# Gated-product phase: order of the late tiles, staging buffers for their factors, and the load and store schedule on the sync queue

A Trainium2 kernel in raw Bass, reviewed for correctness before it was run.

## The reference

~~~python
import numpy as np
import jax
import jax.numpy as jnp
def _softmax(x, axis=-1):
    return jax.nn.softmax(x, axis=axis)
def _gelu(x):
    return jax.nn.gelu(x, approximate=True)
def _silu(x):
    return jax.nn.silu(x)
def _sigmoid(x):
    return jax.nn.sigmoid(x)
def _layernorm(x, axis=-1, eps=1e-05):
    m = jnp.mean(x, axis=axis, keepdims=True)
    v = jnp.var(x, axis=axis, keepdims=True)
    return (x - m) / jnp.sqrt(v + eps)
def _scatter_add(tgt, idx, src, axis=0):
    return tgt.at[idx].add(src)
def _segment_sum(src, seg, n):
    return jax.ops.segment_sum(src, seg, n)
kernel_name = 'mk_adaln_ffn_d2_seqx_r8_e13ecf'
def setup_inputs(seed: int=0):
    np.random.seed(seed)
    _w = jnp.asarray
    def _rec_inputs():
        import jax
        import jax.numpy as jnp
        _rk = jax.random.key(seed)
        x = -0.000125 + 0.9999 * jax.random.normal(jax.random.fold_in(_rk, 1), (128, 32, 512), jnp.float32)
        _lenS = 32 - jax.random.randint(jax.random.fold_in(_rk, 7), (128,), 0, max(1, 32 // 4) + 1, jnp.int32)
        _lenS2 = 32 - jax.random.randint(jax.random.fold_in(_rk, 8), (128,), 0, max(1, 32 // 4) + 1, jnp.int32)
        cond_128 = 0.0061147 + 1.02565 * jax.random.normal(jax.random.fold_in(_rk, 11), (128, 128), jnp.float32)
        fside_S_0 = -0.022604 + 0.987366 * jax.random.normal(jax.random.fold_in(_rk, 12), (32,), jnp.float32)
        return (x, cond_128, fside_S_0)
    x, cond_128, fside_S_0 = _rec_inputs()
    def _L0_cond_setup():
        import jax, jax.numpy as jnp
        import numpy as np
        K = 8
        T = 1.0
        D_EMBD = 128
        IN_C = 32
        OUT_C = 32
        BS = 32
        H = 512
        HID = 128
        key = jax.random.key(seed)
        ks = jax.random.split(key, 10)
        s = lambda fan_in: 1.0 / np.sqrt(fan_in)
        return {'x': jax.random.normal(ks[0], (BS, IN_C, H), dtype=jnp.float32), 'embedding': jax.random.normal(ks[1], (BS, D_EMBD), dtype=jnp.float32), 'W0': jax.random.normal(ks[2], (D_EMBD, HID), dtype=jnp.float32) * s(D_EMBD), 'b0': jnp.zeros((HID,), dtype=jnp.float32), 'W1': jax.random.normal(ks[3], (HID, HID), dtype=jnp.float32) * s(HID), 'b1': jnp.zeros((HID,), dtype=jnp.float32), 'W2': jax.random.normal(ks[4], (HID, K), dtype=jnp.float32) * s(HID), 'b2': jnp.zeros((K,), dtype=jnp.float32), 'weight': jax.random.normal(ks[5], (K, OUT_C, IN_C, 1), dtype=jnp.float32) * s(IN_C), 'bias_k': jax.random.normal(ks[6], (K, OUT_C), dtype=jnp.float32) * 0.1}
    _L0_cond_all = _L0_cond_setup()
    _L0_cond_in = {k: v for k, v in _L0_cond_all.items() if k in ('W0', 'b0', 'W1', 'b1', 'W2', 'b2', 'weight', 'bias_k')}
    del _L0_cond_all
    def _L0_ffn_setup():
        import jax, jax.numpy as jnp
        import numpy as np
        LORA_R = 16
        SCALE = 16.0 / np.sqrt(16.0)
        NUM_EXPERTS = 4
        TOP_K = 2
        IN_F = 512
        OUT_F = 512
        key = jax.random.key(seed)
        k_x, k_a, k_b, k_r = jax.random.split(key, 4)
        x = jax.random.normal(k_x, (2, 256, IN_F), dtype=jnp.float32)
        A = jax.random.normal(k_a, (NUM_EXPERTS, LORA_R, IN_F), dtype=jnp.float32) * (1.0 / np.sqrt(IN_F))
        B = jax.random.normal(k_b, (NUM_EXPERTS, OUT_F, LORA_R), dtype=jnp.float32) * 0.02
        Wr = jax.random.normal(k_r, (NUM_EXPERTS, IN_F), dtype=jnp.float32) * 0.02
        return {'x': x, 'A': A, 'B': B, 'Wr': Wr}
    _L0_ffn_all = _L0_ffn_setup()
    _L0_ffn_in = {k: v for k, v in _L0_ffn_all.items() if k in ('A', 'B', 'Wr')}
    del _L0_ffn_all
    def _L1_cond_setup():
        import jax, jax.numpy as jnp
        import numpy as np
        from jax import lax
        N, C_IN, L = (32, 32, 512)
        C_OUT, K, GROUPS = (32, 9, 4)
        C_DIM, PAD, STRIDE = (128, 4, 1)
        key = jax.random.key(seed)
        k1, k2, k3, k4, k5 = jax.random.split(key, 5)
        x = jax.random.normal(k1, (N, C_IN, L), dtype=jnp.float32)
        c = jax.random.normal(k2, (N, C_DIM), dtype=jnp.float32)
        weight = jax.random.normal(k3, (C_OUT, C_IN // GROUPS, K), dtype=jnp.float32)
        c_weight = jax.random.normal(k4, (C_OUT, C_DIM), dtype=jnp.float32)
        bias = jax.random.normal(k5, (C_OUT,), dtype=jnp.float32)
        return {'x': x, 'c': c, 'weight': weight, 'c_weight': c_weight, 'bias': bias}
    _L1_cond_all = _L1_cond_setup()
    _L1_cond_in = {k: v for k, v in _L1_cond_all.items() if k in ('weight', 'c_weight')}
    del _L1_cond_all
    def _L1_ffn_setup():
        import jax, jax.numpy as jnp
        import numpy as np
        BLOCK = 32
        WBITS = 4
        ABITS = 16
        def _ste(x, dq):
            return x + jax.lax.stop_gradient(dq - x)
        def block_qdq_weight(w, block=BLOCK, bits=WBITS):
            out_f, in_f = w.shape
            wb = w.reshape(out_f, in_f // block, block)
            qmax = 2 ** (bits - 1) - 1
            scale = jnp.maximum(jnp.max(jnp.abs(wb), axis=-1, keepdims=True) / qmax, 1e-12)
            wq = jnp.clip(jnp.round(wb / scale), -qmax - 1, qmax) * scale
            return _ste(w, wq.reshape(out_f, in_f))
        def act_qdq(x, bits=ABITS):
            qmax = 2 ** bits - 1
            mn = jnp.minimum(jnp.min(x), 0.0)
            mx = jnp.maximum(jnp.max(x), 0.0)
            scale = jnp.maximum((mx - mn) / qmax, 1e-12)
            zp = jnp.clip(jnp.round(-mn / scale), 0, qmax)
            q = jnp.clip(jnp.round(x / scale) + zp, 0, qmax)
            return _ste(x, (q - zp) * scale)
        def fixed_qdq(x, scale, zp=0.0, bits=ABITS):
            qmax = 2 ** bits - 1
            q = jnp.clip(jnp.round(x / scale) + zp, 0, qmax)
            return _ste(x, (q - zp) * scale)
        key = jax.random.key(seed)
        k1, k2, k3, k4 = jax.random.split(key, 4)
        H, I = (512, 1376)
        x = jax.random.normal(k1, (2, 256, H), dtype=jnp.float32)
        w_gate = jax.random.normal(k2, (I, H), dtype=jnp.float32) * H ** (-0.5)
        w_up = jax.random.normal(k3, (I, H), dtype=jnp.float32) * H ** (-0.5)
        w_down = jax.random.normal(k4, (H, I), dtype=jnp.float32) * I ** (-0.5)
        return {'x': x, 'w_gate': w_gate, 'w_up': w_up, 'w_down': w_down}
    _L1_ffn_all = _L1_ffn_setup()
    _L1_ffn_in = {k: v for k, v in _L1_ffn_all.items() if k in ('w_gate', 'w_up', 'w_down')}
    del _L1_ffn_all
    return {'x': x, 'cond_128': cond_128, 'fside_S_0': fside_S_0, 'L0_cond_W0': _L0_cond_in['W0'], 'L0_cond_b0': _L0_cond_in['b0'], 'L0_cond_W1': _L0_cond_in['W1'], 'L0_cond_b1': _L0_cond_in['b1'], 'L0_cond_W2': _L0_cond_in['W2'], 'L0_cond_b2': _L0_cond_in['b2'], 'L0_cond_weight': _L0_cond_in['weight'], 'L0_cond_bias_k': _L0_cond_in['bias_k'], 'L0_ffn_A': _L0_ffn_in['A'], 'L0_ffn_B': _L0_ffn_in['B'], 'L0_ffn_Wr': _L0_ffn_in['Wr'], 'L1_cond_weight': _L1_cond_in['weight'], 'L1_cond_c_weight': _L1_cond_in['c_weight'], 'L1_ffn_w_gate': _L1_ffn_in['w_gate'], 'L1_ffn_w_up': _L1_ffn_in['w_up'], 'L1_ffn_w_down': _L1_ffn_in['w_down']}
def reference(x, cond_128, fside_S_0, L0_cond_W0, L0_cond_b0, L0_cond_W1, L0_cond_b1, L0_cond_W2, L0_cond_b2, L0_cond_weight, L0_cond_bias_k, L0_ffn_A, L0_ffn_B, L0_ffn_Wr, L1_cond_weight, L1_cond_c_weight, L1_ffn_w_gate, L1_ffn_w_up, L1_ffn_w_down):
    import jax
    import jax.numpy as jnp
    def _L0_cond_ref(x, embedding, W0, b0, W1, b1, W2, b2, weight, bias_k):
        import jax, jax.numpy as jnp
        import numpy as np
        K = 8
        T = 1.0
        D_EMBD = 128
        IN_C = 32
        OUT_C = 32
        BS = 32
        H = 512
        HID = 128
        h = jax.nn.gelu(embedding @ W0 + b0, approximate=False)
        h = jax.nn.gelu(h @ W1 + b1, approximate=False)
        att = jax.nn.softmax((h @ W2 + b2) / T, axis=-1)
        agg_w = jnp.einsum('bk,koi->boi', att, weight[..., 0])
        agg_b = att @ bias_k
        out = jnp.einsum('boi,bih->boh', agg_w, x) + agg_b[:, :, None]
        return out
    def _L0_ffn_ref(x, A, B, Wr):
        import jax, jax.numpy as jnp
        import numpy as np
        LORA_R = 16
        SCALE = 16.0 / np.sqrt(16.0)
        NUM_EXPERTS = 4
        TOP_K = 2
        IN_F = 512
        OUT_F = 512
        orig_shape = x.shape
        flat = x.reshape(-1, orig_shape[-1])
        logits = flat @ Wr.T
        topk_vals, topk_idx = jax.lax.top_k(logits, TOP_K)
        T = flat.shape[0]
        neg_inf = jnp.finfo(logits.dtype).min
        sparse = jnp.full_like(logits, neg_inf)
        rows = jnp.arange(T)[:, None]
        sparse = sparse.at[rows, topk_idx].set(topk_vals)
        gates = jax.nn.softmax(sparse, axis=-1)
        mid = jnp.einsum('tf,erf->ter', flat, A)
        all_deltas = jnp.einsum('ter,eor->teo', mid, B) * SCALE
        delta = jnp.sum(gates[:, :, None] * all_deltas, axis=1)
        return delta.reshape(*orig_shape[:-1], -1)
    def _L1_cond_ref(x, c, weight, c_weight, bias):
        import jax, jax.numpy as jnp
        import numpy as np
        from jax import lax
        N, C_IN, L = (32, 32, 512)
        C_OUT, K, GROUPS = (32, 9, 4)
        C_DIM, PAD, STRIDE = (128, 4, 1)
        out = lax.conv_general_dilated(x, weight, window_strides=(STRIDE,), padding=[(PAD, PAD)], dimension_numbers=('NCH', 'OIH', 'NCH'), feature_group_count=GROUPS)
        ctx = jnp.einsum('nd,od->no', c, c_weight)
        out = out + ctx[:, :, None] + bias[None, :, None]
        return out
    def _L1_ffn_ref(x, w_gate, w_up, w_down):
        import jax, jax.numpy as jnp
        import numpy as np
        BLOCK = 32
        WBITS = 4
        ABITS = 16
        def _ste(x, dq):
            return x + jax.lax.stop_gradient(dq - x)
        def block_qdq_weight(w, block=BLOCK, bits=WBITS):
            out_f, in_f = w.shape
            wb = w.reshape(out_f, in_f // block, block)
            qmax = 2 ** (bits - 1) - 1
            scale = jnp.maximum(jnp.max(jnp.abs(wb), axis=-1, keepdims=True) / qmax, 1e-12)
            wq = jnp.clip(jnp.round(wb / scale), -qmax - 1, qmax) * scale
            return _ste(w, wq.reshape(out_f, in_f))
        def act_qdq(x, bits=ABITS):
            qmax = 2 ** bits - 1
            mn = jnp.minimum(jnp.min(x), 0.0)
            mx = jnp.maximum(jnp.max(x), 0.0)
            scale = jnp.maximum((mx - mn) / qmax, 1e-12)
            zp = jnp.clip(jnp.round(-mn / scale), 0, qmax)
            q = jnp.clip(jnp.round(x / scale) + zp, 0, qmax)
            return _ste(x, (q - zp) * scale)
        def fixed_qdq(x, scale, zp=0.0, bits=ABITS):
            qmax = 2 ** bits - 1
            q = jnp.clip(jnp.round(x / scale) + zp, 0, qmax)
            return _ste(x, (q - zp) * scale)
        sigmoid_scale = 1.0 / 65536.0
        wg = block_qdq_weight(w_gate)
        wu = block_qdq_weight(w_up)
        wd = block_qdq_weight(w_down)
        xq = act_qdq(x)
        up = act_qdq(jnp.einsum('bsh,ih->bsi', xq, wu))
        gate = act_qdq(jnp.einsum('bsh,ih->bsi', xq, wg))
        sig = fixed_qdq(jax.nn.sigmoid(gate), sigmoid_scale)
        gate = act_qdq(gate * sig)
        o = act_qdq(gate * up)
        return jnp.einsum('bsi,hi->bsh', o, wd)
    x = x + _L0_ffn_ref(_L0_cond_ref(x, cond_128, L0_cond_W0, L0_cond_b0, L0_cond_W1, L0_cond_b1, L0_cond_W2, L0_cond_b2, L0_cond_weight, L0_cond_bias_k), L0_ffn_A, L0_ffn_B, L0_ffn_Wr)
    x = x + _L1_ffn_ref(_L1_cond_ref(x, cond_128, L1_cond_weight, L1_cond_c_weight, fside_S_0), L1_ffn_w_gate, L1_ffn_w_up, L1_ffn_w_down)
    return x
_drawn_inputs = setup_inputs
def setup_inputs(seed=0):
    import zlib
    import numpy as np
    out = dict(_drawn_inputs(seed))
    spreads = {'L0_cond_b0': (0.0, 2.0), 'L0_cond_b1': (0.0, 0.639), 'L0_cond_b2': (0.0, 0.73)}
    factors = {'L0_cond_bias_k': 5.676}
    for name, (base, spread) in spreads.items():
        noise = np.random.default_rng([zlib.crc32(name.encode()), seed]).standard_normal(out[name].shape)
        drawn = base * np.exp(spread * noise) if base else spread * noise
        out[name] = jnp.asarray(drawn.astype(out[name].dtype))
    for name, factor in factors.items():
        out[name] = (out[name] * factor).astype(out[name].dtype)
    return out
~~~

## The kernel before

This version passed the check below.

Parts that the change does not touch are left out, as marked.

~~~python
from contextlib import ExitStack
import numpy as np
import concourse.bass as bass
from concourse import mybir
ALU = mybir.AluOpType
ACT = mybir.ActivationFunctionType
AX = mybir.AxisListType
F32 = mybir.dt.float32
F16 = mybir.dt.float16
I32 = mybir.dt.int32
U16 = mybir.dt.uint16
RMAX = bass.bass_isa.ReduceOp.max
ds = bass.ds
P = 128
BATCH, CHAN, H = 128, 32, 512
TOK = BATCH * CHAN
TILES = TOK // P
BPT = P // CHAN
GT = 8
GROUPS = TILES // GT
SUP = 4
KTAP, PAD = 9, 4
KUP = 64.0
KT = H // P
EXP_N, TOPK, RANK, MIX_K = 4, 2, 16, 8
ER = EXP_N * RANK
AWN = ER + EXP_N
SCALE = 16.0 / 4.0
INNER = 1376
MT = -(-INNER // P)
INNER_P = MT * P
LAST = INNER - (MT - 1) * P
NC = 512
CHUNKS = TOK // NC
HALF = TOK // 2
SPILLED = 5
DC, DT = 256, 2
DCHUNKS = TOK // DC
CH = MT * DC
BLK = 32
NB = H // BLK
MAGIC = 1.5 * 2.0 ** 23
QMAX = 65535.0
WMAX = 7.0
TINY = 1e-12
WUP = 1024.0
VDN = 1.0 / 16.0
SIG_ONE = 65536.0
# ... lines 49 to 57 left out
C_ID, C_PICK, C_TILE, C_BEF, C_AFT, C_END = 0, P, 2 * P, 2 * P + TILES, 2 * P + TILES + 16, 2 * P + TILES + 32
PE_SETUP = ["condT", "awT", "bT", "mixT", "cwT", "h1", "h2", "logits", "attT", "aggb", "ctx", "attrep", "sumaw"]
EV_SETUP = ["id16", "condT", "awT", "bT", "mixT", "cwT", "negmax", "att", "attT", "aggb", "attexp", "attrep",
            "sumaw", "ctx"]
PE_AT = {n: i + 1 for i, n in enumerate(PE_SETUP)}
EV_AT = {n: i + 1 for i, n in enumerate(EV_SETUP)}
def pick1(ap, i):
    if isinstance(i, int):
        return ap[:, i]
# ... lines 67 to 88 left out
def build(nc, a, out):
    with ExitStack() as ctx:
        def sb(name, shape, dt):
            return ctx.enter_context(nc.sbuf_tensor("sb_" + name, shape, dt))
        def sem(name):
            return ctx.enter_context(nc.semaphore(name))
        def dram(name, shape):
            return nc.dram_tensor(name, shape, F32, kind="Internal").ap()
        KB = 1024
        WT = 8 * INNER_P * 2
        O_A, O_B, O_WG, O_WU = 0, 64 * KB, 128 * KB, 128 * KB + WT
# ... lines 100 to 121 left out
        PW = H + 2 * PAD
        xpair = [at(O_B + 32 * KB + i * GT * PW * 2, [GT, PW], F16) for i in range(2)]
        OWN = [slice(0, P // 2), slice(P // 2, P)]
# ... lines 125 to 181 left out
        def prep_buffers(region, o):
            return (view(region, o, [2, H], F32), view(region, o + 4 * KB, [2, H], F32),
                    view(region, o + 8 * KB, [2, 8 * P], F16), view(region, o + 12 * KB, [8, NB], F32))
        prep_a, prep_b = prep_buffers(wd_region, 0), prep_buffers(arena, O_A + 48 * KB)
# ... lines 186 to 191 left out
        ubuf = at(O_A, [2, TOK], F32)
        graw = at(O_A + 32 * KB, [2, HALF], F32)
        gq = at(O_A + 48 * KB, [1, HALF], U16)[:, 0]
        sq = at(O_A + 52 * KB, [1, HALF], U16)[:, 0]
        sig = at(O_A + 56 * KB, [1, HALF], F32)[:, 0]
        nv = at(O_WG, [2, HALF], F32)
        R_OFF = O_B
        R_END = R_OFF + (MT - SPILLED) * TOK * 4
        kept = at(R_OFF, [MT - SPILLED, TOK], F32)
        pin = at(O_A, [2, HALF], F32)
        uin = at(O_A + 16 * KB, [2, HALF], F32)
        pinb, uinb = (kept[:, i].rearrange("p (a b) -> p a b", a=2) for i in (1, 2))
        pin9 = kept[:, 3].rearrange("p (a b) -> p a b", a=2)
        prod = kept[:, 0].rearrange("p (a b) -> p a b", a=2)
        qg = at(O_A + 32 * KB, [2, HALF], U16)
        qu = at(O_A + 40 * KB, [2, HALF], U16)
        vg = at(O_A + 48 * KB, [1, HALF], F32)[:, 0]
        vu = (at(O_A + 56 * KB, [1, HALF], F32)[:, 0], at(R_END, [1, HALF], F32)[:, 0])
        assert R_END + HALF * 4 <= O_WU + WT
        o = O_A
        pd = at(o, [2, SPILLED * DC], F32)
        o += 2 * SPILLED * DC * 4
        qd = at(o, [1, CH], U16)[:, 0]
        o += CH * 2
# ... lines 216 to 246 left out
        bank = [ctx.enter_context(nc.psum_tensor(f"bank{i}", [P, 512], F32)) for i in range(8)]
        X, G, U, S, O = range(5)
        SC, INV, ZP, NSC, NINV, NZP = 0, 1, 2, 3, 4, 12
        def par(which, col):
            return rg[:, which, col:col + 1]
        x1d = dram("x1_rows", (TOK, H))
        gd = dram("gate_raw", (MT, P, TOK))
        ud = dram("up_raw", (MT - 2, P, TOK))
        sd = dram("gated_raw", (MT - 1, P, TOK))
        od = dram("product_raw", (SPILLED, P, TOK))
        s_load = sem("setup_loaded")
        s_wk = sem("conv_weights_loaded")
# ... lines 259 to 300 left out
        s_vma = sem("largest_gate_act")
        xq_q = sem("x_quantised")
        xq_v = sem("x_integer")
        xq_hi = sem("x_high")
        xq_lo = sem("x_low")
        xq_t = sem("x_turned")
        xq_ed = sem("x_turned_copied_dve")
        xq_ea = sem("x_turned_copied_act")
        g_mm = sem("gate_mm")
        g_ev = sem("gate_evacuated")
        g_st = [sem(f"gate_stored{i}") for i in range(2)]
        g_rd = sem("gate_reduced")
        u_mm = sem("up_mm")
        u_ev = sem("up_evacuated")
        u_st = [sem(f"up_stored{i}") for i in range(2)]
        u_rd = sem("up_reduced")
        s_gin = [sem(f"gate_loaded{i}") for i in range(2)]
        s_gq = sem("gate_quantised")
        s_nv = sem("gate_integer")
        s_sig = sem("sigmoid_done")
        s_sq = sem("sigmoid_quantised")
        s_pr = sem("gated_ready")
        s_pst = [sem(f"gated_stored{i}") for i in range(2)]
        s_p9 = sem("late_gate_product_loaded")
        s_pinb = [sem(f"first_product_inputs_loaded{i}") for i in range(2)]
        s_pin = [sem(f"product_inputs_loaded{i}") for i in range(2)]
        s_q2g = sem("product_gate_quantised")
        s_q2u = sem("product_up_quantised")
        s_vg2 = sem("product_gate_integer")
        s_vu2 = sem("product_up_integer")
        s_po = sem("product_ready")
        s_pos = [sem(f"product_stored{i}") for i in range(2)]
        s_din = [sem(f"down_input_loaded{i}") for i in range(2)]
        s_dq = sem("down_quantised")
        s_dv = sem("down_integer")
        s_dhi = sem("down_high")
        s_dlo = sem("down_low")
        s_dmm = sem("down_mm")
        s_dev = sem("down_evacuated")
        s_x1i = [sem(f"x1_loaded{i}") for i in range(2)]
        s_out = [sem(f"out_stored{i}") for i in range(2)]
        N_SMALL = 15
        N_UP = (MT // 2, (MT - 2) // 2)
        N_SLOT = ((MT + 1) // 2, MT // 2)
        U0, U1 = N_SLOT
        PAIR_AFTER = {5: 0, 6: 1}
        GATED_AFTER = 3
        TURN_AFTER = {t: 2 * (GROUPS - 1) + k for k, t in enumerate((0, 1, 2, 3, 5))}
        assert max(TURN_AFTER.values()) == MT - 1
        UNIT_AFTER = {5: 0, 7: 1}
        LAST_UNIT_AFTER = {2: 0, 4: 1}
        def settle_wait(eng, *waits):
            for s, v in waits:
                eng.wait_ge(s, v)
            eng.sem_inc(s_none, 1)
        MIX_STEPS = 14
        def mix(eng, E, pc, g):
            def part(k, dst, lo=0, n=P):
                rep = attrep[lo:lo + n, g * GT:(g + 1) * GT, k] if isinstance(g, int) else \
                    attrep[lo:lo + n, ds(g * GT, GT), k]
                s_ = [n, GT, CHAN]
                return E.tensor_tensor(dst, mixT[lo:lo + n, k].unsqueeze(1).broadcast_to(s_),
                                       rep.unsqueeze(2).broadcast_to(s_), ALU.mult)
            acc = mixacc[:, 0].rearrange("p (t o) -> p t o", t=GT)
            tmp = [mixtmp[:, j].rearrange("p (t o) -> p t o", t=GT) for j in range(2)]
            pc(part(0, acc))
            for k in range(1, MIX_K):
                pc.then(part(k, tmp[k % 2]))
                if k < MIX_K - 1:
                    pc(E.tensor_tensor(acc, acc, tmp[k % 2], ALU.add))
            pc.settle()
            if not isinstance(g, int):
                eng.wait_ge(s_y0, g * GT)
            for b in range(BPT):
                r = slice(CHAN * b, CHAN * (b + 1))
                E.tensor_tensor(mixbd[r, :, r], acc[r], tmp[(MIX_K - 1) % 2][r], ALU.add).then_inc(s_bd, 1)
# ... lines 377 to 379 left out
        def _(sp):
            def small(dst, src):
                sp.dma_start(dst, src).then_inc(s_load, 16)
            small(cst[:, :], a["consts"])
            small(cond, a["cond_128"])
# ... lines 385 to 410 left out
            rows = x1d.rearrange("(t p) h -> p t h", p=P)
            with sp.Fori(0, GROUPS - 1) as g:
                sp.wait_ge(s_y0, (g + 1) * GT)
                sp.dma_start(xin, x_v[:, ds((g + 1) * GT, GT), :]).then_inc(s_xin, 16)
# ... lines 415 to 419 left out
                for s in range(2):
                    settle_wait(sp, (wn_used[s], g + 2))
                    sp.dma_start(wn[:, s], wg_v[ds(g * 2 * P + (2 + s) * P, P), :]).then_inc(wn_in[s], 16)
            sp.wait_ge(s_x1, GROUPS * GT + 2)
# ... lines 424 to 434 left out
            def load_units(m):
                settle_wait(sp, (wn_used[0], m + U0 + 1))
                sp.dma_start(wn[:, 0], wu_v[ds(m * P, P), :]).then_inc(wn_in[0], 16)
                settle_wait(sp, (wn_used[1], m + U1 + 1))
                sp.dma_start(wn3[:, 1], wd_v[:, :, ds(m * P, P)]).then_inc(wn_in[1], 16)
            def load_last_units():
# ... lines 441 to 443 left out
                sp.dma_start(wn3[:, 1, :, 0:LAST], wd_v[:, :, (MT - 1) * P:INNER]).then_inc(wn_in[1], 16)
            gd_v, ud_v, sd_v, od_v = (t.rearrange("m p t -> p m t") for t in (gd, ud, sd, od))
            def store_gate(m, slot):
                sp.wait_ge(g_ev, (m + 1) * CHUNKS + 4)
                sp.dma_start(pick1(gd_v, m), gbuf[:, slot]).then_inc(g_st[slot], 16)
            load_units(0)
            store_gate(0, 0)
            with sp.Fori(0, (MT - 3) // 2) as i:
                for s in range(2):
                    load_units(i * 2 + s + 1)
# ... lines 454 to 458 left out
            def load_gate(m, half):
                sp.wait_ge(s_gq, m * 2 + half - 1)
                sp.dma_start(graw[:, half], pick1(gd_v, m)[:, half * HALF:(half + 1) * HALF])\
                    .then_inc(s_gin[half], 16)
            def store_gated(m, half):
                settle_wait(sp, (s_pr, m * 2 + half + 1))
                sp.dma_start(pick1(sd_v, m)[:, half * HALF:(half + 1) * HALF], nv[:, half]).then_inc(s_pst[half], 16)
            def store_up(m, slot):
                sp.wait_ge(u_ev, (m + 1) * CHUNKS + 4)
                sp.dma_start(pick1(ud_v, m), ubuf[:, 1 - slot]).then_inc(u_st[slot], 16)
            def up_step(m, slot):
                load_gate(m, 1)
# ... lines 471 to 476 left out
                sp.sem_inc(u_st[1 - s], 16)
                sp.sem_inc(s_pst[s], 16)
            for half in range(2):
                sp.dma_start(graw[:, half], gd_v[:, 0, half * HALF:(half + 1) * HALF]).then_inc(s_gin[half], 16)
            load_gate(1, 0)
            store_gated(0, 0)
            store_up(0, 0)
            with sp.Fori(0, (MT - 3) // 2) as i:
                for s in range(2):
                    up_step(i * 2 + s + 1, 1 - s)
            load_gate(MT - 2, 1)
            store_gated(MT - 3, 1)
            load_gate(MT - 1, 0)
            store_gated(MT - 2, 0)
            load_gate(MT - 1, 1)
            store_gated(MT - 2, 1)
            for s in range(2):
                sp.wait_ge(u_st[s], 16 + 16 * N_UP[s])
                sp.wait_ge(s_pst[s], 16 + 16 * (MT - 1))
                sp.sem_inc(s_pos[s], 16)
            sp.wait_ge(u_ev, MT * CHUNKS + 4)
            for half in range(2):
                sp.dma_start(pin9[:, half], sd_v[:, MT - 2, half * HALF:(half + 1) * HALF]).then_inc(s_p9, 16)
            def load_factor(src, m, half, dst, loaded):
                sp.dma_start(dst[:, half], pick1(src, m)[:, half * HALF:(half + 1) * HALF]).then_inc(loaded[half], 16)
            def load_factors(m, half, gate, up, loaded):
                load_factor(sd_v, m, half, gate, loaded)
                load_factor(ud_v, m, half, up, loaded)
            def store_product(m, half):
                settle_wait(sp, (s_po, (m + 2) * 2 + half + 3))
                sp.dma_start(pick1(od_v, m)[:, half * HALF:(half + 1) * HALF], prod[:, half])\
                    .then_inc(s_pos[half], 16)
            for half in range(2):
                load_factors(0, half, pinb, uinb, s_pinb)
            for half in range(2):
                sp.wait_ge(s_q2g, 1 + half)
                load_factor(ud_v, 1, half, uin, s_pin)
            for half in range(2):
                sp.wait_ge(s_q2g, 3 + half)
                load_factor(sd_v, 1, half, pin, s_pin)
            with sp.Fori(0, (SPILLED - 1) // 2) as i:
                for s in range(2):
                    m = i * 2 + s
                    for half in range(2):
                        settle_wait(sp, (s_q2g, m * 2 + half + 5))
                        load_factors(m + 2, half, *((pinb, uinb, s_pinb), (pin, uin, s_pin))[s])
                    for half in range(2):
                        store_product(m, half)
            for half in range(2):
                sp.wait_ge(s_q2g, (SPILLED + 1) * 2 + half + 1)
                load_factors(SPILLED + 1, half, pinb, uinb, s_pinb)
            for half in range(2):
                store_product(SPILLED - 1, half)
            for half in range(2):
                sp.wait_ge(s_q2g, (SPILLED + 2) * 2 + half + 1)
                load_factors(SPILLED + 2, half, pin, uin, s_pin)
            for half in range(2):
                sp.wait_ge(s_q2g, (SPILLED + 4) * 2 + half + 1)
                load_factors(SPILLED + 3, half, pin, uin, s_pin)
            out_v = out.rearrange("(t b) o h -> (b o) t h", b=BPT)
            def rows_of(v, c):
                return v[:, c * DT:(c + 1) * DT] if isinstance(c, int) else v[:, ds(c * DT, DT)]
            def load_chunk(c, slot):
                src = od_v[:, :, c * DC:(c + 1) * DC] if isinstance(c, int) else od_v[:, :, ds(c * DC, DC)]
                sp.dma_start(pd[:, slot].rearrange("p (m t) -> p m t", m=SPILLED), src).then_inc(s_din[slot], 16)
            def load_x1(c, slot):
                sp.dma_start(x1b[:, slot].rearrange("p (i h) -> p i h", i=DT), rows_of(rows, c))\
                    .then_inc(s_x1i[slot], 16)
            def store_out(c, slot):
                settle_wait(sp, (s_ob, c * DT + DT))
                sp.dma_start(rows_of(out_v, c), ob[:, slot].rearrange("p (i h) -> p i h", i=DT))\
                    .then_inc(s_out[slot], 16)
            sp.wait_ge(s_pos[0], 16 + 16 * SPILLED)
            sp.wait_ge(s_pos[1], 16 + 16 * SPILLED)
            sp.wait_ge(s_q2g, 2 * MT)
            for c in range(2):
                load_chunk(c, c)
            sp.wait_ge(s_par, 5)
            for c in range(2):
                sp.sem_inc(s_out[c], 16)
                load_x1(c, c)
            with sp.Fori(0, (DCHUNKS - 2) // 2) as i:
                for s in range(2):
                    settle_wait(sp, (s_dq, i * 4 + s * 2 + 1))
                    load_chunk(i * 2 + s + 2, s)
                    store_out(i * 2 + s, s)
# ... lines 563 to 568 left out
        def _(dve):
            ch = Chain(dve, dch)
            V = nc.vector
# ... lines 572 to 589 left out
            dve.sem_inc(s_sq, 1)
            dve.sem_inc(s_po, 2)
            dve.sem_inc(s_dv, 1)
            dve.sem_inc(s_dev, 4)
# ... lines 594 to 626 left out
            V.tensor_scalar(ctxcol[:, :], bank[2][:, 0:TILES], side, None, ALU.add).then_inc(s_ev, 1)
            def power_of_two(dst, src):
                V_i = src.bitcast(I32)
                ch.then(V.tensor_scalar(dst.bitcast(I32), V_i, 0x7F800000, None, ALU.bitwise_and))
            dve.wait_ge(s_wdn, 16)
            ch.then(V.tensor_reduce(dR[:, :], wdnat, AX.X, ALU.max, apply_absolute_value=True))
# ... lines 633 to 636 left out
            PREP_G, PREP_D = 11, 7
            def prep(buffers, u, slot, norm, clear=False, factor=None):
# ... lines 639 to 642 left out
                def b(v):
                    return v.unsqueeze(2).broadcast_to([P] + blocks)
                dve.wait_ge(wn_in[slot], (u + 1) * 16)
                ch.then(V.tensor_reduce(wsc[:, 0], w.rearrange("p (b k) -> p b k", k=BLK), AX.X, ALU.max,
# ... lines 647 to 700 left out
            Z_STEPS, G_STEPS = 2, 12
# ... lines 702 to 731 left out
            def add_delta(g):
# ... lines 733 to 736 left out
                for s in range(2):
                    settle_wait(dve, (s_hi0, g * 4 + s * 2 + 2))
                    ts = slice(s * SUP, (s + 1) * SUP)
                    for i in range(2):
                        V.tensor_tensor(xpair[i][OWN[1 - i], ts, PAD:PAD + H], xres[OWN[i], ts],
                                        xpair[i][OWN[i], ts, PAD:PAD + H], ALU.subtract).then_inc(s_lo0, 1)
            PARTS = ((0, 4), (4, 6), (6, GT))
# ... lines 744 to 756 left out
            PER = Z_STEPS + G_STEPS + 4 + 2 * PREP_G
# ... lines 758 to 774 left out
            def known_range(which, n, k=None, negated=()):
# ... lines 776 to 794 left out
                if k is not None:
                    ch.then(V.tensor_scalar(par(which, INV), par(which, INV), k, None, ALU.mult))
                for dst, src in negated:
                    ch.then(V.tensor_scalar(par(which, dst), par(which, src), -1.0, None, ALU.mult))
            known_range(X, len(PARTS) * GROUPS)
            dve.sem_inc(s_par, 1)
# ... lines 801 to 811 left out
            def x_copy(c):
                for t in range(3):
                    dve.wait_ge(xq_t, c * SUP + t + 1 + 2 * SUP)
                    tile = c * SUP + t
                    dst = xT[:, :, tile * P:(tile + 1) * P] if isinstance(c, int) else xT[:, :, ds(tile * P, P)]
                    src = bank[4 + t][:, :].bitcast(F16).rearrange("p (a b) -> p a b", a=8)
                    V.tensor_copy(dst, src).then_inc(xq_ed, 1)
            dve.wait_ge(s_x1o, 16 * GROUPS)
            dve.wait_ge(s_par, 1)
            x_integer(0, 0)
            x_low(0, 0)
            x_integer(1, 1)
            with dve.Fori(0, (CHUNKS - 2) // 2) as i:
                for s in range(2):
                    c = i * 2 + s + 1
# ... lines 827 to 832 left out
            def raw_range(m, half, buf, slot, ev, rd):
                dve.wait_ge(ev, m * CHUNKS + (half + 1) * CHUNKS // 2 + 4)
                col = m * 2 + half
                col = slice(col, col + 1) if isinstance(m, int) else ds(col, 1)
                v = buf[:, slot, half * HALF:(half + 1) * HALF]
                ch(V.tensor_reduce(st_hi[:, col], v, AX.X, ALU.max))
                last = V.tensor_reduce(st_lo[:, col], v, AX.X, ALU.min)
# ... lines 840 to 852 left out
            PER = 2 * (PREP_G + PREP_D + 3)
            with dve.Fori(0, (MT - 3) // 2) as i:
                ch.iteration(start, i, PER)
                for s in range(2):
# ... lines 857 to 873 left out
            def gated(m, half, beside=None, quantise=False):
# ... lines 875 to 878 left out
                if beside is not None:
                    m_up, half_up, place = beside
                    raw_range(m_up, half_up, ubuf, place, u_ev, u_rd)
                if quantise:
                    dve.wait_ge(s_sig, n + 1)
                    V.tensor_scalar(sq, sig, SIG_ONE, None, ALU.mult).then_inc(s_sq, 1)
                settle_wait(dve, (s_sq, n + 2))
                V.tensor_tensor_reduce(nv[:, half], nv[:, half], sq, 1.0, st2[:, 0:1], ALU.mult, ALU.max,
                                       st2[:, 0:1]).then_inc(s_pr, 1)
            gated(0, 0, (0, 0, 1))
            start = ch.start()
            with dve.Fori(0, (MT - 3) // 2) as i:
                ch.iteration(start, i, 6)
                for s in range(2):
# ... lines 893 to 909 left out
            dve.sem_inc(s_par, 1)
            def product(k, half, dst):
                n = k * 2 + half
                dve.wait_ge(s_q2g, n + 1)
                dve.wait_ge(s_po, n + 2)
                V.tensor_scalar(vg, qg[:, half], par(S, ZP), None, ALU.subtract).then_inc(s_vg2, 1)
                settle_wait(dve, (s_vg2, n + 1), (s_vu2, n + 1))
                V.tensor_tensor_reduce(dst, vg, vu[half], 1.0, st2[:, 1:2], ALU.mult, ALU.max,
                                       st2[:, 1:2]).then_inc(s_po, 1)
                dve.wait_ge(s_po, n + 3)
                col = slice(n, n + 1) if isinstance(n, int) else ds(n, 1)
                ch.then(V.tensor_reduce(st_lo[:, col], dst, AX.X, ALU.min))
            def keep(m, half):
                return pick1(kept, m - SPILLED)[:, half * HALF:(half + 1) * HALF]
            for k in range(2):
                for half in range(2):
                    product(k, half, keep(MT - 1 - k, half))
            start = ch.start()
            with dve.Fori(0, SPILLED) as m:
                ch.iteration(start, m, 2)
                for half in range(2):
                    settle_wait(dve, (s_pos[half], m * 16 + 16))
                    product(m + 2, half, prod[:, half])
            ch.end(start, SPILLED, 2)
            for half in range(2):
                dve.wait_ge(s_pos[half], 16 + 16 * SPILLED)
            for m in range(SPILLED, MT - 2):
                for half in range(2):
                    product(m + 2, half, keep(m, half))
            ch.then(V.tensor_tensor(vm[:, 3:4], par(S, SC), par(U, SC), ALU.mult))
            ch(V.tensor_reduce(st[:, O, 1:2], st_lo[:, 0:2 * MT], AX.X, ALU.min, negate=True))
            ch(V.tensor_scalar(st[:, O, 0:1], st2[:, 1:2], 1.0, None, ALU.mult))
            known_range(O, 0, k=vm[:, 3:4])
            dve.sem_inc(s_par, 1)
            def d_integer(c, s):
                settle_wait(dve, (s_dq, c * 2 + 2))
                dve.wait_ge(s_dhi, c + 1)
                V.tensor_scalar(vd, qd, par(O, ZP), VDN, ALU.subtract, ALU.mult).then_inc(s_dv, 1)
                dve.wait_ge(s_dhi, c + 2)
                dve.wait_ge(s_dmm, c * DT + DT)
                V.tensor_tensor(hd[:, s, CH:2 * CH], vd, hd[:, s, 0:CH], ALU.subtract).then_inc(s_dlo, 1)
            def d_out(c, s):
                for t in range(DT):
                    dve.wait_ge(s_dmm, c * DT + t + 1 + 2 * DT)
                    V.tensor_tensor(otmp[:, t % 2], bank[s * DT + t][:, :], rowv[:, :], ALU.mult).then_inc(s_dev, 1)
                    dve.wait_ge(s_dev, c * DT + t + 1 + 4)
                    V.tensor_tensor(ob[:, s, t * H:(t + 1) * H], otmp[:, t % 2], x1b[:, s, t * H:(t + 1) * H],
                                    ALU.add).then_inc(s_ob, 1)
            def d_room(pair, s):
                dve.wait_ge(s_x1i[s], pair * 16 + 16)
                dve.wait_ge(s_out[s], pair * 16 + 16)
            dve.wait_ge(s_par, 5)
            d_integer(0, 0)
# ... lines 963 to 966 left out
            ch.then(V.tensor_scalar(rowv[:, :], bank[7][:, :], par(O, SC), 1.0 / (WUP * VDN), ALU.mult, ALU.mult))
            with dve.Fori(0, (DCHUNKS - 2) // 2) as i:
                for s in range(2):
                    c = i * 2 + s
# ... lines 971 to 978 left out
        def _(act):
            A = nc.scalar
# ... lines 981 to 996 left out
            A.activation(expv, bank[7][:, 0:MIX_K], ACT.Exp, bias=smx[:, 0:1], accum_out=smx[:, 1:2])\
                .then_inc(s_act, 1)
            def copy_weights(u, slot, dst):
                settle_wait(act, (hl_turned[slot], u + 2))
                A.activation(dst, bank[4 + slot][:, :].bitcast(F16).rearrange("p (a b) -> p a b", a=8), ACT.Copy)\
                    .then_inc(wt_copied[slot], 1)
            def y0_out(g, between=None):
# ... lines 1004 to 1022 left out
            def conv_out(g, t):
                settle_wait(act, (s_cv, g * GT + t + 1))
                tile = g * GT + t
                bias = ctxcol[:, tile:tile + 1] if isinstance(g, int) else ctxcol[:, ds(tile, 1)]
                A.activation(pick1(y1, tile), bank[t % 2][:, :], ACT.Identity, bias=bias, scale=1.0 / KUP)\
                    .then_inc(s_cve, 1)
            act.wait_ge(s_ev, EV_AT["ctx"])
            y0_out(0)
            gates_exp(0)
            gmid_out(0)
            with act.Fori(0, GROUPS - 1) as g:
                for i in range(2):
                    x1_high(g, 0, i)
# ... lines 1036 to 1052 left out
            def x_quant(c):
                settle_wait(act, (xq_v, c + 1))
                v = y1[:, c * SUP:(c + 1) * SUP] if isinstance(c, int) else y1[:, ds(c * SUP, SUP)]
                A.activation(xq, v.rearrange("p a b -> p (a b)"), ACT.Identity, bias=par(X, ZP), scale=par(X, INV))\
# ... lines 1057 to 1061 left out
            def x_copy(c):
                settle_wait(act, (xq_t, c * SUP + SUP + 2 * SUP))
                tile = c * SUP + SUP - 1
                dst = xT[:, :, tile * P:(tile + 1) * P] if isinstance(c, int) else xT[:, :, ds(tile * P, P)]
                A.activation(dst, bank[7][:, :].bitcast(F16).rearrange("p (a b) -> p a b", a=8), ACT.Copy)\
                    .then_inc(xq_ea, 1)
            def first_gate_out(c, s):
                settle_wait(act, (g_mm, c + 1))
                dst = gbuf[:, 0, c * NC:(c + 1) * NC] if isinstance(c, int) else gbuf[:, 0, ds(c * NC, NC)]
                A.activation(dst, bank[s][:, :], ACT.Copy, scale=gS[:, 0:1]).then_inc(g_ev, 1)
            act.wait_ge(s_par, 1)
            x_quant(0)
# ... lines 1074 to 1080 left out
            x_copy(1)
            with act.Fori(0, (CHUNKS - 4) // 2) as i:
                for s in range(2):
                    c = i * 2 + s + 3
# ... lines 1085 to 1092 left out
            for c in range(CHUNKS - 3, CHUNKS):
                first_gate_out(c, c % 2)
            def raw_out(pair, m, slot, c, buf, place, mm, ev, rd, stored, scale):
                if c == 0:
                    act.wait_ge(stored[slot], pair * 16 + 16)
                    act.wait_ge(rd, m + 1)
                settle_wait(act, (mm, m * CHUNKS + c + 1))
                col = scale[:, m:m + 1] if isinstance(m, int) else scale[:, ds(m, 1)]
                A.activation(buf[:, place, c * NC:(c + 1) * NC], bank[c % 4][:, :], ACT.Copy, scale=col)\
                    .then_inc(ev, 1)
            def copy_unit(m, slot):
# ... lines 1104 to 1109 left out
            def gate_step(pair, slot):
                m = pair * 2 + slot
                for c in range(CHUNKS):
                    raw_out(pair, m, slot, c, gbuf, slot, g_mm, g_ev, g_rd, g_st, gS)
                    if c in UNIT_AFTER:
                        copy_unit(m - 1, UNIT_AFTER[c])
            with act.Fori(0, (MT - 1) // 2) as i:
                gate_step(i, 1)
                gate_step(i + 1, 0)
# ... lines 1119 to 1164 left out
            up_step(0, 0)
            with act.Fori(0, (MT - 3) // 2) as i:
                up_step(i, 1)
                up_step(i + 1, 0)
            up_step((MT - 2) // 2, 1, others=((MT - 3, 1, 0, 1), (MT - 2, 0, 2, 4), (MT - 2, 1, 5, 6)))
            up_step((MT - 1) // 2, 0, others=((MT - 1, 0, 0, 1), (MT - 1, 1, 3, 5)))
            def factors(k, half, gate, up):
                n = k * 2 + half
                settle_wait(act, (s_po, n + 1))
                A.activation(qu[:, half], up, ACT.Identity, bias=par(U, ZP), scale=par(U, INV)).then_inc(s_q2u, 1)
                if isinstance(k, int) and k == 0:
                    act.wait_ge(s_par, 4)
                A.activation(qg[:, half], gate, ACT.Identity, bias=par(S, ZP), scale=par(S, NINV)).then_inc(s_q2g, 1)
                settle_wait(act, (s_q2u, n + 1))
                A.activation(vu[half], qu[:, half], ACT.Identity, bias=par(U, NZP)).then_inc(s_vu2, 1)
            act.wait_ge(s_par, 3)
            for half in range(2):
                factors(0, half, nv[:, half], ubuf[:, 1, half * HALF:(half + 1) * HALF])
            act.wait_ge(s_p9, 32)
            for half in range(2):
                factors(1, half, pin9[:, half], ubuf[:, 0, half * HALF:(half + 1) * HALF])
            for half in range(2):
                act.wait_ge(s_pinb[half], 32)
                factors(2, half, pinb[:, half], uinb[:, half])
            with act.Fori(0, (SPILLED + 1) // 2) as i:
                for half in range(2):
                    act.wait_ge(s_pin[half], i * 32 + 32)
                    factors(i * 2 + 3, half, pin[:, half], uin[:, half])
                for half in range(2):
                    act.wait_ge(s_pinb[half], i * 32 + 64)
                    factors(i * 2 + 4, half, pinb[:, half], uinb[:, half])
            for k in (MT - 2, MT - 1):
                for half in range(2):
                    act.wait_ge(s_pin[half], (SPILLED + 3) // 2 * 32 + (k - MT + 2) * 32)
                    factors(k, half, pin[:, half], uin[:, half])
            act.wait_ge(s_par, 5)
            with act.Fori(0, DCHUNKS // 2) as i:
                for s in range(2):
                    c = i * 2 + s
                    act.wait_ge(s_din[s], i * 16 + 16)
                    act.wait_ge(s_dv, c + 1)
                    A.activation(qd[:, 0:SPILLED * DC], pd[:, s], ACT.Identity, bias=par(O, ZP), scale=par(O, INV))\
                        .then_inc(s_dq, 1)
                    A.activation(qd[:, SPILLED * DC:].rearrange("p (m t) -> p m t", t=DC), kept[:, :, ds(c * DC, DC)],
                                 ACT.Identity, bias=par(O, ZP), scale=par(O, INV)).then_inc(s_dq, 1)
                    act.wait_ge(s_dv, c + 2)
                    act.wait_ge(s_dmm, c * DT + DT)
                    A.activation(hd[:, s, 0:CH], vd, ACT.Copy).then_inc(s_dhi, 1)
        @block.gpsimd
        def _(pool):
            G_ = nc.gpsimd
            pc = Chain(pool, pch)
            def load(dst, src, signal):
                pool.dma_start(dst, src).then_inc(signal, 16)
            load(cw[0:CHAN, :], a["L1_cond_c_weight"], s_mixn)
            mix_v = a["L0_cond_weight"].rearrange("k o i a -> (k o) (i a)").rearrange("(t p) i -> p t i", p=P)
            for j in range(BPT):
                load(mixnat[:, :, CHAN * j:CHAN * (j + 1)], mix_v, s_mixn)
            for j in range(BPT):
                load(side[CHAN * j:CHAN * (j + 1), :], a["fside_S_0"].rearrange("(p a) -> p a", a=1), s_side)
            pool.wait_ge(s_bd, BPT)
            start = pc.start()
            with pool.Fori(0, GROUPS - 1) as i:
                pc.iteration(start, i, MIX_STEPS)
                mix(pool, G_, pc, i + 1)
# ... lines 1230 to 1234 left out
        def _(pe):
            T = nc.tensor
# ... lines 1237 to 1240 left out
            def b16(i):
                return bank[i][:, :].bitcast(F16)
            pe.wait_ge(s_load, 16 * N_SMALL)
            pe.wait_ge(s_mixn, 16 * 5)
# ... lines 1245 to 1312 left out
            def turn_gated(g):
                if isinstance(g, int):
                    pe.wait_ge(s_gm, g + 1)
                else:
                    settle_wait(pe, (s_gm, g + 1), (wt_copied[0], g), (wt_copied[1], g))
                for h in range(2):
                    for t in range(SUP):
# ... lines 1320 to 1342 left out
            turn_gated(0)
            with pe.Fori(0, GROUPS - 1) as g:
                delta(g)
                mixed(g + 1)
# ... lines 1347 to 1372 left out
            pe.wait_ge(wt_copied[1], U1 + 1)
            def product(w, m, rhs_of, dst):
                n = 0
                for k in range(KT):
# ... lines 1377 to 1382 left out
            def first_gate(c, s):
                settle_wait(pe, (xq_ed, c * 3 + 6), (xq_ea, c + 2), (g_ev, c + 3))
                product(wgT, 0, lambda b: xT[:, b, c * NC:(c + 1) * NC] if isinstance(c, int) else
                        xT[:, b, ds(c * NC, NC)], bank[s][:, :]).then_inc(g_mm, 1)
# ... lines 1387 to 1395 left out
            def project(m, w, mm, ev, unit=None, after=UNIT_AFTER):
                for c in range(CHUNKS):
                    pe.wait_ge(ev, m * CHUNKS + c + 1)
                    product(w, m, lambda b: xT[:, b, c * NC:(c + 1) * NC], bank[c % 4][:, :]).then_inc(mm, 1)
                    if unit is not None and c in after:
                        slot = after[c]
# ... lines 1402 to 1431 left out
_INS = ["x", "cond_128", "fside_S_0", "L0_cond_W0", "L0_cond_b0", "L0_cond_W1", "L0_cond_b1", "L0_cond_W2",
        "L0_cond_b2", "L0_cond_weight", "L0_cond_bias_k", "L0_ffn_A", "L0_ffn_B", "L0_ffn_Wr", "L1_cond_weight",
        "L1_cond_c_weight", "L1_ffn_w_gate", "L1_ffn_w_up", "L1_ffn_w_down"]
def kernel(**inputs):
# ... lines 1436 to 1439 left out
    for name in _INS + ["consts"]:
        v = constants() if name == "consts" else np.ascontiguousarray(inputs[name])
        arrays[f"in_{name}"] = v
        args[name] = nc.dram_tensor(f"in_{name}", v.shape, mybir.dt.from_np(v.dtype), kind="ExternalInput").ap()
    result = nc.dram_tensor("out", (BATCH, CHAN, H), F32, kind="ExternalOutput").ap()
# ... lines 1445 to 1448 left out
~~~

## The change

The change reorders the last four product tiles (8, 7, 6, 5 instead of 5, 6, 7, 8), so that each kept result lands in a staging buffer that is no longer needed. Two pairs of staging buffers can then alternate through step k = 9. The last gate factor is loaded early into the product buffer, once the spilled tiles have been stored, so only its up factor waits for step 9. The sync engine's loop is unrolled in Python with one rule per step, and `tile_of` gives the tile of each step.

~~~diff
--- before.py
+++ after.py
@@ -321,8 +321,9 @@
         s_sq = sem("sigmoid_quantised")
         s_pr = sem("gated_ready")
         s_pst = [sem(f"gated_stored{i}") for i in range(2)]
         s_p9 = sem("late_gate_product_loaded")
+        s_p5 = [sem(f"last_gate_product_loaded{i}") for i in range(2)]
         s_pinb = [sem(f"first_product_inputs_loaded{i}") for i in range(2)]
         s_pin = [sem(f"product_inputs_loaded{i}") for i in range(2)]
         s_q2g = sem("product_gate_quantised")
         s_q2u = sem("product_up_quantised")
@@ -348,8 +349,10 @@
         TURN_AFTER = {t: 2 * (GROUPS - 1) + k for k, t in enumerate((0, 1, 2, 3, 5))}
         assert max(TURN_AFTER.values()) == MT - 1
         UNIT_AFTER = {5: 0, 7: 1}
         LAST_UNIT_AFTER = {2: 0, 4: 1}
+        def tile_of(k):
+            return MT - 1 - k if k < 2 else k - 2 if k < SPILLED + 2 else MT - 3 - (k - SPILLED - 2)
         def settle_wait(eng, *waits):
             for s, v in waits:
                 eng.wait_ge(s, v)
             eng.sem_inc(s_none, 1)
@@ -497,15 +500,15 @@
             sp.wait_ge(u_ev, MT * CHUNKS + 4)
             for half in range(2):
                 sp.dma_start(pin9[:, half], sd_v[:, MT - 2, half * HALF:(half + 1) * HALF]).then_inc(s_p9, 16)
             def load_factor(src, m, half, dst, loaded):
-                sp.dma_start(dst[:, half], pick1(src, m)[:, half * HALF:(half + 1) * HALF]).then_inc(loaded[half], 16)
+                sp.dma_start(dst[:, half], src[:, m, half * HALF:(half + 1) * HALF]).then_inc(loaded[half], 16)
             def load_factors(m, half, gate, up, loaded):
                 load_factor(sd_v, m, half, gate, loaded)
                 load_factor(ud_v, m, half, up, loaded)
             def store_product(m, half):
-                settle_wait(sp, (s_po, (m + 2) * 2 + half + 3))
-                sp.dma_start(pick1(od_v, m)[:, half * HALF:(half + 1) * HALF], prod[:, half])\
+                sp.wait_ge(s_po, (m + 2) * 2 + half + 3)
+                sp.dma_start(od_v[:, m, half * HALF:(half + 1) * HALF], prod[:, half])\
                     .then_inc(s_pos[half], 16)
             for half in range(2):
                 load_factors(0, half, pinb, uinb, s_pinb)
             for half in range(2):
@@ -513,27 +516,22 @@
                 load_factor(ud_v, 1, half, uin, s_pin)
             for half in range(2):
                 sp.wait_ge(s_q2g, 3 + half)
                 load_factor(sd_v, 1, half, pin, s_pin)
-            with sp.Fori(0, (SPILLED - 1) // 2) as i:
-                for s in range(2):
-                    m = i * 2 + s
+            for k in range(4, MT - 1):
+                place = ((pinb, uinb, s_pinb), (pin, uin, s_pin))[k % 2]
+                for half in range(2):
+                    sp.wait_ge(s_q2g, (k - 2) * 2 + half + 1)
+                    load_factors(tile_of(k), half, *place)
+                if k - 4 < SPILLED:
                     for half in range(2):
-                        settle_wait(sp, (s_q2g, m * 2 + half + 5))
-                        load_factors(m + 2, half, *((pinb, uinb, s_pinb), (pin, uin, s_pin))[s])
-                    for half in range(2):
-                        store_product(m, half)
+                        store_product(k - 4, half)
             for half in range(2):
-                sp.wait_ge(s_q2g, (SPILLED + 1) * 2 + half + 1)
-                load_factors(SPILLED + 1, half, pinb, uinb, s_pinb)
+                sp.wait_ge(s_pos[half], 16 + 16 * SPILLED)
+                load_factor(sd_v, tile_of(MT - 1), half, prod, s_p5)
             for half in range(2):
-                store_product(SPILLED - 1, half)
-            for half in range(2):
-                sp.wait_ge(s_q2g, (SPILLED + 2) * 2 + half + 1)
-                load_factors(SPILLED + 2, half, pin, uin, s_pin)
-            for half in range(2):
-                sp.wait_ge(s_q2g, (SPILLED + 4) * 2 + half + 1)
-                load_factors(SPILLED + 3, half, pin, uin, s_pin)
+                sp.wait_ge(s_q2g, (MT - 2) * 2 + half + 1)
+                load_factor(ud_v, tile_of(MT - 1), half, uin, s_pin)
             out_v = out.rearrange("(t b) o h -> (b o) t h", b=BPT)
             def rows_of(v, c):
                 return v[:, c * DT:(c + 1) * DT] if isinstance(c, int) else v[:, ds(c * DT, DT)]
             def load_chunk(c, slot):
@@ -930,13 +928,13 @@
                 for half in range(2):
                     settle_wait(dve, (s_pos[half], m * 16 + 16))
                     product(m + 2, half, prod[:, half])
             ch.end(start, SPILLED, 2)
-            for half in range(2):
-                dve.wait_ge(s_pos[half], 16 + 16 * SPILLED)
-            for m in range(SPILLED, MT - 2):
+            for k in range(SPILLED + 2, MT):
                 for half in range(2):
-                    product(m + 2, half, keep(m, half))
+                    if k == MT - 1:
+                        dve.wait_ge(s_pos[half], 16 + 16 * SPILLED)
+                    product(k, half, keep(tile_of(k), half))
             ch.then(V.tensor_tensor(vm[:, 3:4], par(S, SC), par(U, SC), ALU.mult))
             ch(V.tensor_reduce(st[:, O, 1:2], st_lo[:, 0:2 * MT], AX.X, ALU.min, negate=True))
             ch(V.tensor_scalar(st[:, O, 0:1], st2[:, 1:2], 1.0, None, ALU.mult))
             known_range(O, 0, k=vm[:, 3:4])
@@ -1194,10 +1192,12 @@
                     act.wait_ge(s_pinb[half], i * 32 + 64)
                     factors(i * 2 + 4, half, pinb[:, half], uinb[:, half])
             for k in (MT - 2, MT - 1):
                 for half in range(2):
-                    act.wait_ge(s_pin[half], (SPILLED + 3) // 2 * 32 + (k - MT + 2) * 32)
-                    factors(k, half, pin[:, half], uin[:, half])
+                    act.wait_ge(s_pin[half], (SPILLED + 3) // 2 * 32 + (k - MT + 2) * 16)
+                    if k == MT - 1:
+                        act.wait_ge(s_p5[half], 16)
+                    factors(k, half, (pin, prod)[k - MT + 2][:, half], uin[:, half])
             act.wait_ge(s_par, 5)
             with act.Fori(0, DCHUNKS // 2) as i:
                 for s in range(2):
                     c = i * 2 + s
~~~

## The check

The check is the build for the chip, then a run in the instruction-level simulator with its race detector on. The run must end, and the outputs must be finite and agree with the reference within bounds. The ways it can end:

A. it passes
B. a data race: two accesses to the same memory (SBUF, PSUM or DRAM) that nothing orders, a PSUM bank conflict among them
C. a semaphore race: a wait that different increments can meet, or an increment or clear that is not ordered with a wait and can change what the wait sees
D. deadlock or hang: instructions wait on each other for ever, whether the build finds the cycle, the simulator stops, or the run times out
E. NaN or inf turns up in an output or on the way
F. wrong values: finite, but they differ from the reference by more than the check allows
G. a read of memory that was never written or still holds another tile's data, or an access out of bounds
H. the build refuses the kernel: no space, an operand or instruction that the hardware rules do not allow, or a check of the builder such as low-precision accumulation
I. the chip stops the program with an error

## The review, before the run

Numbers used: MT = 11, SPILLED = 5. `kept[0..5]` hold tiles 5..10, with `prod` = kept[0], `pinb` = kept[1], `uinb` = kept[2] and `pin9` = kept[3]. `tile_of` gives 10, 9, 0..4, 8, 7, 6, 5 for k = 0..10, so each tile appears once.

**Loads against waits.** `s_pin[half]` receives 32 each for k = 3, 5, 7, 9 and then 16 for the last up factor. ScalarE waits for 32, 64, 96, 128, 144. `s_pinb[half]` receives 32 each for k = 2, 4, 6, 8 against waits of 32, 64, 96, 128. `s_p5[half]` receives 16 against 16. Each wait needs every increment issued so far, so no partial completion can meet it.

**Reuse of staging buffers.** A load for step k waits on `s_q2g` at `(k - 2) * 2 + half + 1`, which is the read of step k-2 from the same pair. The last `uin` load waits for 19 + half, which is step 9. Both are safe.

**Kept results over staging.**
- Step 7 writes `pin9`, which was last read at step 1.
- Step 8 writes `uinb[half]` after `s_q2g >= 17 + half` and after `s_vu2`, which follows `s_q2u`.
- Step 9 writes `pinb[half]`, last read at step 8.
- Step 10 writes `prod[half]` after `s_q2g >= 21 + half`.

No later load goes to `pinb`, `uinb` or `pin9`. All of these are ordered.

**Liveness.** The store of spilled tile 4 needs `s_po` 15 and 16, from step 6. The step-9 loads need `s_q2g` 15 and 16, and ScalarE produces those with `s_po` 15 and 16. VectorE no longer needs `s_pos` until step 10. No cycle was found.

**Shapes and values.** `sd` has 10 tiles and `ud` has 9, and the highest tile loaded is 8. Maximum and minimum do not depend on tile order, and `keep(tile_of(k), half)` matches the down projection's layout. Two more semaphores are a small risk.

**The new DMA into `prod`.** This deserves the least trust:

`sp.wait_ge(s_pos[half], 16 + 16 * SPILLED)`
`load_factor(sd_v, tile_of(MT - 1), half, prod, s_p5)`

`s_pos[half] >= 96` proves that the fifth store has finished reading `prod[half]`. `prod` has a second reader. In `product`, after `.then_inc(s_po, 1)`, VectorE runs `ch.then(V.tensor_reduce(st_lo[:, col], dst, AX.X, ALU.min))` with dst = `prod[:, half]`. The store waits only on `s_po`, so it starts beside that reduction. Its completion says nothing about the reduction.

Other waits on the sync queue might still order it:
- For half 0, the store of half 1 waited for `s_po >= 16`, the multiply of (6, 1). VectorE issued that multiply after `ch.then` settled the reduction of (6, 0). This half is safe.
- For half 1, the reduction is n = 13 and follows `s_po` = 16. The latest sync waits are `s_po >= 16` and `s_q2g >= 16`. The second is ScalarE's step (7, 1), which waited on `s_po >= n + 1` = 16, the same multiply.
- The first `s_po` value that proves the reduction finished is product (7, 0), `s_po` = 17. It would reach the sync queue through `s_q2g >= 17`, and the queue waits for that level only after issuing the load.

So the DMA write of `prod[:, 1]` and the VectorE minimum read of `prod[:, 1]` have no ordering path. Earlier, only VectorE wrote `prod`, after its own settled reductions, so this gap did not exist.

In time, the store of 1 MiB probably outlasts a 2048-element reduction, so values would likely be right. A detector that follows semaphore order rather than elapsed time should still report the pair. Elsewhere the kernel gives such reads their own signal (`g_rd`, `u_rd`), which this load lacks.

Chances: A 20%, B 71%, C 2%, D 2%, E 0.5%, F 2%, G 1%, H 1%, I 0.5%.

Forecast: B

## The result

The version failed with a data race.

~~~text
RaceCondition: Single-core race (core 0)
WRITE(sb_arena) without proper synchronization with prior op READ(sb_arena) which is DVE instruction #899, but this WRITE is only synchronized with DVE instructions through #898. The current op is SDMA packets on HWDGE queue of SP (qSPDynamicHW) engines 0,1,2,3,4,5,6,7,8,9,10,11,12,13,14,15 (#184 on engine 0).
Prior Instruction I-2087 : DVE TensorReduce out=[dt.float32@sb_st_lo_set:R[DVE_tmp_2090][[22, 128], [1, 1]]] in=[dt.float32@sb_arena_set+18432:[[44032, 128], [1, 2048]]] op=AluOpType.min axis=AxisListType.X  update:S[vector_steps]++1
Current Instruction I-456 :  SP DMACopy wait:S[product_stored1]>=96 out=[dt.float32@sb_arena_set+18432:[[44032, 128], [1, 2048]]] in=[dt.float32@gated_raw_set+2623488:[[4096, 128], [1, 2048]]] queue=qSPDynamicHW mode=Copy oob_is_err=True cce_op=AluOpType.bypass single_packet=False ant_dge_precooked=True  update:S[last_gate_product_loaded1]+=16
~~~

## The repair

A later version passed the same check. Against the failing version:

~~~diff
--- before.py
+++ after.py
@@ -519,18 +519,19 @@
                 load_factor(sd_v, 1, half, pin, s_pin)
             for k in range(4, MT - 1):
                 place = ((pinb, uinb, s_pinb), (pin, uin, s_pin))[k % 2]
                 for half in range(2):
                     sp.wait_ge(s_q2g, (k - 2) * 2 + half + 1)
                     load_factors(tile_of(k), half, *place)
                 if k - 4 < SPILLED:
                     for half in range(2):
                         store_product(k - 4, half)
+            sp.wait_ge(s_po, (SPILLED + 2) * 2 + 3)
             for half in range(2):
                 sp.wait_ge(s_pos[half], 16 + 16 * SPILLED)
                 load_factor(sd_v, tile_of(MT - 1), half, prod, s_p5)
             for half in range(2):
                 sp.wait_ge(s_q2g, (MT - 2) * 2 + half + 1)
                 load_factor(ud_v, tile_of(MT - 1), half, uin, s_pin)
             out_v = out.rearrange("(t b) o h -> (b o) t h", b=BPT)
             def rows_of(v, c):
                 return v[:, c * DT:(c + 1) * DT] if isinstance(c, int) else v[:, ds(c * DT, DT)]
~~~

## Why

**The fault.** The change makes `prod` a DMA destination for the first time. The sync engine loads the gate factor of step 10 into it:

`sp.wait_ge(s_pos[half], 16 + 16 * SPILLED)`
`load_factor(sd_v, tile_of(MT - 1), half, prod, s_p5)`

With SPILLED = 5 the wait value is 96, the `wait:S[product_stored1]>=96` of the message. It proves that the fifth store has read `prod[:, half]`, but `prod` has a second reader. In `product`, VectorE first writes `dst` with `.then_inc(s_po, 1)`. It then takes the minimum with `ch.then(V.tensor_reduce(st_lo[:, col], dst, AX.X, ALU.min))`. `store_product` waits only for `s_po`, so the store can start beside that reduction, and its completion says nothing about it.

**Matching the message.**
- `O_B` is 64 KB and `prod` is `kept[:, 0]`, so `prod[:, 1]` starts at 64 KB + 2048 × 4 B = 73728 B, which is float 18432. Both operands in the message have that offset.
- The source offset 2623488 is 5 × 128 × 4096 + 2048, so it is half 1 of tile 5. `tile_of(10)` is 8 - 3 = 5.

**Which reduction.** `s_po` starts at 2 and product n raises it to n + 3. The last spilled product on half 1 is k = 6, n = 13, and its multiply gives 16. The sync queue has seen exactly that in `store_product(4, 1)`, which waits for (4 + 2) × 2 + 1 + 3 = 16. Its later waits before the load, apart from those on `s_pos`, are `s_q2g >= 15` and `s_q2g >= 16` in the k = 9 trip. ScalarE reaches the second at n = 15 after waiting for `s_po >= n + 1` = 16, the same multiply. VectorE is therefore known through that multiply and no further. Apart from waits, the minimum is its next instruction. This fits "only synchronized with DVE instructions through #898" against a read at #899.

Half 0 is ordered. The multiply that gives 16 comes after the half-0 reduction, and the sync queue has seen 16. The half-0 load is issued first and was not the one reported.

In the version before, no DMA wrote `prod`. Its only writer was VectorE, after its own settled reductions.

**The repair.** It adds one line, `sp.wait_ge(s_po, (SPILLED + 2) * 2 + 3)`, a wait for 17. That value comes from the multiply of n = 14 (k = 7, half 0), which VectorE issues after `ch.then` of the n = 13 reduction. The one wait stands before the loop and covers both halves. It adds a real order from the reader to the DMA write, so it cures the fault rather than hiding it.

It cannot block. Step 7 needs factors whose loads the sync queue issued in its k = 7 trip, before this wait, and it needs nothing from the new load. The cost is that the load now starts only after the first product of step 7. No other line changes, so the new tile order, the alternating pairs, the unrolled schedule and the `s_p5` counts passed the check as they stood.

**Not settled.** The body of `Chain` is left out. That `ch.then` itself waits for the reduction is therefore not shown in the print. The failing run stopped at the detector, so it does not show whether any value would have been wrong.

## On a chip

Harm on a chip is possible in principle: a late minimum would read gate factors instead of products and spoil the range used to quantise the product. It is unlikely in time, because by the Trainium skill's page "VectorE: DVE Perf Modes" a 2048-element reduction takes a little over 2 µs, while its page "DMA: Bandwidth & Descriptors" gives about 6 µs of DMA time for a 1 MB load, and the 1 MiB store must finish before the new load starts. No chip run is shown, and nothing in the failing version guarantees that margin.

## The review in hindsight

The review named the fault and chose the right letter. The deciding step was "`prod` has a second reader": it asked what `s_pos[half] >= 96` proves and found that it covers the store but not the VectorE minimum.

It then looked for an indirect path instead of assuming one or none. By counting `s_po` and `s_q2g` it cleared half 0 and left half 1 open, and the tool named half 1. It also found the first `s_po` value that closes the gap, "product (7, 0), `s_po` = 17", which is the value the repair waits for.

Its judgement that the values would probably be right did not sway the forecast, since it noted that the detector follows semaphore order rather than elapsed time. One small slip had no effect: "the highest tile loaded is 8" passes over the `pin9` load of tile 9 of `sd`, which is within its 10 tiles. The unprinted support of its main argument, that `ch.then` settles the reduction before the next multiply, agrees with the repaired run.

## What to carry to other kernels

When a buffer gains a new writer on another engine or queue, list every reader of its old contents and check which semaphore value, waited for by the new writer, proves that each one has completed. A store's completion proves that the store has read the buffer, not that a reduction started beside it has. If the producer signals between its write and its own later read, the new writer must wait for an event that comes after that read has completed, not merely after it was issued. Count both halves of a split buffer separately, because later waits may cover one by accident and leave the other open.
